# A change to a kernel

A Trainium2 kernel in Tile. Each change is traced through the code before it is run; then its result is given, and at the end why.

## The kernel

This version passes the check below. Parts that the changes do not touch are left out, as marked.

~~~python
from contextlib import ExitStack
import concourse.bass as bass
import concourse.tile as tile
from concourse import mybir
from concourse.masks import make_identity, make_upper_triangular
from concourse._compat import with_exitstack
F32 = mybir.dt.float32
I32 = mybir.dt.int32
AF = mybir.ActivationFunctionType
ALU = mybir.AluOpType
AX = mybir.AxisListType
PSUM = bass.MemoryType.PSUM
P = 128
BANK = 512
BS = 256
def over_middle(ap, n):
    return ap.unsqueeze(1).to_broadcast([ap.shape[0], n, ap.shape[1]])
def over_last(ap, n):
    return ap.unsqueeze(2).to_broadcast([ap.shape[0], ap.shape[1], n])
@with_exitstack
def conv_ssm_attn_moe_kernel(ctx: ExitStack, tc: tile.TileContext, a: dict, out: bass.AP):
    nc = tc.nc
    x = a["x"]
    NB, HH, WW, C = x.shape
    L = HH * WW
    DN = a["L0_conv_w_in"].shape[1]
    R = a["L0_conv_w_dt"].shape[0]
    NS = a["L0_conv_A_log"].shape[1]
    NE, _, HID = a["L1_ffn_w1"].shape
    NT = L // P
    NTA = NB * NT
    CK = C // P
    DK = DN // P
    HK = HID // P
    NHALF = L // BANK
    TPB = BANK // P
    ROWS = BANK // WW
    BT = BS // P
    NBLK = 2 * NB * L // BS + NE - 1
    assert 2 * NS == P
    xf = x.rearrange("b h w c -> (b h w) c")
    of = out.rearrange("b h w c -> (b h w) c")
    const = ctx.enter_context(tc.tile_pool(name="const", bufs=1))
    dram = ctx.enter_context(tc.tile_pool(name="dram", bufs=1, space=bass.MemoryType.DRAM))
    td = dram.tile([NB * L, C], F32, name="td")
    def rows(ap, b):
        return ap[b * L : (b + 1) * L, :].rearrange("(g p) c -> p g c", p=P)
    ident = const.tile([P, P], F32, name="ident")
    make_identity(nc, ident)
    eps5 = const.tile([P, 1], F32, name="eps5")
    nc.vector.memset(eps5, 1e-5)
# ... lines 52 to 57 left out
    def load_column(name, k, pool, lo=0):
        t = pool.tile([P, k], F32, name=f"{name.lower()}_col")
        with nc.allow_non_contiguous_dma(reason="small vectors, once"):
            nc.scalar.dma_start(
                out=t, in_=a[name][lo : lo + k * P].rearrange("(k p) -> p k", p=P)
            )
        return t
    def load_bcast(name, n, pool):
        t = pool.tile([P, n], F32, name=f"{name.lower()}_row")
        nc.scalar.dma_start(out=t, in_=a[name].partition_broadcast(P))
        return t
    def token_layernorm(pool, dst, src, n, tag):
        st = pool.tile([P, n, 6], F32, name="ln_stats", tag=tag + "st")
        mv = pool.tile([P, n, 2], F32, name="ln_mv", tag=tag + "mv")
        for i in range(n):
            nc.vector.bn_stats(st[:, i, :], src[:, i, :])
            nc.vector.bn_aggr(mv[:, i, :], st[:, i, :])
        rs = pool.tile([P, n], F32, name="ln_rs", tag=tag + "rs")
        nc.scalar.activation(rs, mv[:, :, 1], AF.Sqrt, bias=eps5)
        nc.vector.reciprocal(rs, rs)
        for i in range(n):
            nc.vector.tensor_scalar(
                dst[:, i, :], src[:, i, :], mv[:, i, 0:1], rs[:, i : i + 1],
                ALU.subtract, ALU.mult,
            )
    def transposed(psum, src, n, evacuate, tag):
        for ck in range(CK):
            for half in range(n // TPB):
                ps = psum.tile([P, BANK], F32, name="ps_t", tag=tag)
                for j in range(TPB):
                    nc.tensor.transpose(
                        ps[:, j * P : (j + 1) * P],
                        src[:, half * TPB + j, ck * P : (ck + 1) * P],
                        ident,
                    )
                evacuate(ck, half, ps)
    def blk(i, n=BANK):
# ... lines 95 to 100 stand in the diff
        b_in = load_column("L0_conv_b_in", DK, w0)
        cw = w0.tile([P, DK, 9], F32, name="cw")
        with nc.allow_non_contiguous_dma(reason="small, once"):
            for m in range(DK):
                nc.scalar.dma_start(
                    out=cw[:, m, :],
                    in_=a["L0_conv_conv_w"][:, :, 0, m * P : (m + 1) * P].rearrange(
                        "i j p -> p (i j)"
                    ),
# ... lines 110 to 118 stand in the diff
        dsk = load_column("L0_conv_D_skip", DK, w0)
        g2 = load_column("L0_conv_ln2_g", DK, w0)
# ... lines 121 to 379 stand in the diff
    xd = dram.tile([NB * L, C], F32, name="xd")
    yd = dram.tile([NBLK * BS, C], F32, name="yd")
    with tc.tile_pool(name="wa", bufs=1) as wa, tc.tile_pool(name="att", bufs=1) as att, \
            tc.tile_pool(name="sm", bufs=2) as sm, \
            tc.tile_pool(name="ps_b", bufs=2, space=PSUM) as ps_b, \
            tc.tile_pool(name="ps_k", bufs=1, space=PSUM) as ps_k:
        wqkv = load_rows("L1_attn_W_qkv", CK, 3 * C, wa)
        bqkv = load_bcast("L1_attn_b_qkv", 3 * C, wa)
        bv = load_column("L1_attn_b_qkv", CK, wa, lo=2 * C)
        wout = load_rows("L1_attn_W_out", CK, C, wa)
        bout = load_bcast("L1_attn_b_out", C, wa)
        wg = load_rows("L1_ffn_gate_w", CK, NE, wa)
        gb = load_bcast("L1_ffn_gate_b", NE, wa)
        iota = wa.tile([P, NE], F32, name="iota")
        nc.gpsimd.iota(
            iota, [[1, NE]], base=NE, channel_multiplier=0, allow_small_or_imprecise_dtypes=True
        )
        for b in range(NB):
            tb = att.tile([P, NT, C], F32, name="tb1", bufs=2)
            nc.sync.dma_start(out=tb, in_=rows(td, b))
            xh = att.tile([P, NT, C], F32, name="xh")
            token_layernorm(sm, xh, tb, NT, "ln2")
            xhT = att.tile([P, CK, L], F32, name="xhT")
            transposed(
                ps_b, xh, NT,
                lambda ck, half, ps: nc.scalar.copy(xhT[:, ck, blk(half)], ps), "pt",
            )
            v = att.tile([P, NT, C], F32, name="v")
            sqd = [att.tile([P, NT, C], F32, name="q2"), att.tile([P, NT, C], F32, name="k2")]
            mv = sm.tile([P, 2, NT, 2], F32, name="qk_mv")
            for i in range(NT):
                pqk = ps_b.tile([P, 2, C], F32, name="pqk")
                pv = ps_b.tile([P, C], F32, name="pvo", tag="pvo")
                for ck in range(CK):
                    nc.tensor.matmul(
                        pqk.rearrange("p s c -> p (s c)"), xhT[:, ck, blk(i, P)],
                        wqkv[:, ck, : 2 * C], start=(ck == 0), stop=(ck == CK - 1),
                    )
                for ck in range(CK):
                    nc.tensor.matmul(
                        pv, xhT[:, ck, blk(i, P)], wqkv[:, ck, 2 * C :],
                        start=(ck == 0), stop=(ck == CK - 1),
                    )
                nc.vector.tensor_tensor(v[:, i, :], pv, bqkv[:, 2 * C :], ALU.add)
                for s in range(2):
                    nc.vector.tensor_tensor(
                        sqd[s][:, i, :], pqk[:, s, :], bqkv[:, s * C : (s + 1) * C], ALU.add
                    )
                    st = sm.tile([P, 6], F32, name="qk_st")
                    nc.vector.bn_stats(st, sqd[s][:, i, :])
                    nc.vector.bn_aggr(mv[:, s, i, :], st)
            rs = sm.tile([P, 2, NT], F32, name="qk_rs")
            nc.vector.tensor_scalar(rs, mv[:, :, :, 1], float(C), 1e-7, ALU.mult, ALU.add)
            nc.vector.reciprocal(rs, rs)
            qs = sm.tile([P, NT], F32, name="q_ss")
            ksq = att.tile([P, NT, C], F32, name="ksq")
            for i in range(NT):
                for s in range(2):
                    t = sqd[s][:, i, :]
                    nc.vector.tensor_scalar(t, t, mv[:, s, i, 0:1], None, ALU.subtract)
                    nc.scalar.activation(t, t, AF.Square)
                    nc.vector.tensor_scalar(t, t, rs[:, s, i : i + 1], None, ALU.mult)
# ... lines 442 to 446 left out
            nc.scalar.activation(qs, qs, AF.Sqrt)
            nc.vector.tensor_scalar(qs, qs, 1e-12, None, ALU.max)
            nc.vector.reciprocal(qs, qs)
            for i in range(NT):
                nc.vector.tensor_scalar(
                    sqd[0][:, i, :], sqd[0][:, i, :], qs[:, i : i + 1], None, ALU.mult
                )
            kv = sm.tile([P, CK, C], F32, name="kv")
            for ck in range(CK):
                pkv = ps_k.tile([P, C], F32, name="pkv")
                pkn = ps_k.tile([P, 1], F32, name="pkn")
                for i in range(NT):
                    nc.tensor.matmul(
                        pkv, sqd[1][:, i, blk(ck, P)], v[:, i, :],
                        start=(i == 0), stop=(i == NT - 1),
                    )
                for i in range(NT):
                    nc.tensor.matmul(
                        pkn, ksq[:, i, blk(ck, P)], ones, start=(i == 0), stop=(i == NT - 1)
                    )
                nk = sm.tile([P, 1], F32, name="nk")
                nc.scalar.activation(nk, pkn, AF.Sqrt)
                nc.vector.tensor_scalar(nk, nk, 1e-12, None, ALU.max)
                nc.vector.reciprocal(nk, nk)
                nc.vector.tensor_scalar(
                    kv[:, ck, :], pkv, nk, 1.0 / float(L) ** 0.5, ALU.mult, ALU.mult
                )
            q2T = att.tile([P, CK, L], F32, name="q2T")
            transposed(
                ps_b, sqd[0], NT,
                lambda ck, half, ps: nc.scalar.copy(q2T[:, ck, blk(half)], ps), "pt",
            )
            aT = att.tile([P, CK, L], F32, name="aT")
            for m in range(CK):
                for half in range(NHALF):
                    pa = ps_b.tile([P, BANK], F32, name="pa", tag="pt")
                    for ck in range(CK):
                        nc.tensor.matmul(
                            pa, wqkv[:, ck, 2 * C + m * P : 2 * C + (m + 1) * P],
                            xhT[:, ck, blk(half)], start=(ck == 0), stop=False,
                        )
                    for ck in range(CK):
                        nc.tensor.matmul(
                            pa, kv[:, ck, blk(m, P)], q2T[:, ck, blk(half)],
                            start=False, stop=(ck == CK - 1),
                        )
                    nc.vector.tensor_scalar(
                        aT[:, m, blk(half)], pa, bv[:, m : m + 1], None, ALU.add
                    )
            for i in range(NT):
                po = ps_b.tile([P, C], F32, name="po1", tag="pvo")
                for m in range(CK):
                    nc.tensor.matmul(
                        po, aT[:, m, blk(i, P)], wout[:, m, :],
                        start=(m == 0), stop=(m == CK - 1),
                    )
                o = sm.tile([P, C], F32, name="o1")
                nc.vector.tensor_tensor(o, po, bout, ALU.add)
                nc.gpsimd.tensor_tensor(tb[:, i, :], tb[:, i, :], o, ALU.add)
            nc.sync.dma_start(out=rows(td, b), in_=tb)
            xe = att.tile([P, NT, C], F32, name="xe", tag="xh")
            token_layernorm(sm, xe, tb, NT, "ln3")
            nc.sync.dma_start(out=rows(xd, b), in_=xe)
            xeT = att.tile([P, CK, L], F32, name="xeT", tag="xhT")
            transposed(
                ps_b, xe, NT,
                lambda ck, half, ps: nc.scalar.copy(xeT[:, ck, blk(half)], ps), "pt",
            )
            pr = sm.tile([P, NT, NE], F32, name="pr")
            for i in range(NT):
                pg = ps_b.tile([P, NE], F32, name="pg", tag="pvo")
                for ck in range(CK):
                    nc.tensor.matmul(
                        pg, xeT[:, ck, blk(i, P)], wg[:, ck, :],
                        start=(ck == 0), stop=(ck == CK - 1),
                    )
                nc.vector.tensor_tensor(pr[:, i, :], pg, gb, ALU.add)
            m1 = sm.tile([P, NT], F32, name="m1")
            m2 = sm.tile([P, NT], F32, name="m2")
            nc.vector.tensor_reduce(m1, pr, AX.X, ALU.max)
            nc.vector.tensor_tensor(pr, pr, over_last(m1, NE), ALU.subtract)
            nc.scalar.activation(pr, pr, AF.Exp)
            nc.vector.tensor_reduce(m1, pr, AX.X, ALU.add)
            nc.vector.reciprocal(m1, m1)
            nc.vector.tensor_tensor(pr, pr, over_last(m1, NE), ALU.mult)
# ... lines 532 to 536 left out
            for k, top in enumerate((m1, m2)):
                nc.vector.tensor_reduce(top, rest, AX.X, ALU.max)
                nc.vector.tensor_tensor(cand, rest, over_last(top, NE), ALU.is_equal)
                nc.vector.scalar_tensor_tensor(
                    cand, cand, -float(NE), over_middle(iota, NT), ALU.mult, ALU.add
                )
                nc.vector.tensor_reduce(first, cand, AX.X, ALU.min)
                nc.vector.tensor_tensor(hot[k], cand, over_last(first, NE), ALU.is_equal)
                if k == 0:
                    nc.vector.scalar_tensor_tensor(
                        rest, hot[0], -2.0, rest, ALU.mult, ALU.add
# ... lines 548 to 558 left out
    with tc.tile_pool(name="rt", bufs=1) as rt, tc.tile_pool(name="rt2", bufs=3) as rt2, \
            tc.tile_pool(name="ps_r", bufs=1, space=PSUM) as ps_r:
# ... lines 561 to 575 left out
        before = rt.tile([P, P], F32, name="before")
        make_upper_triangular(nc, before, 1.0, diag=False)
# ... lines 578 to 586 left out
        flat = hot2.rearrange("p e g -> p (e g)")
        ptot = ps_r.tile([P, BANK], F32, name="ptot")
        nc.tensor.matmul(ptot, every, flat, start=True, stop=True)
        prank = ps_r.tile([P, BANK], F32, name="prank")
        nc.tensor.matmul(prank, before, flat, start=True, stop=True)
        run = rt.tile([P, NE, NTA], F32, name="run")
# ... lines 593 to 601 left out
        nb = rt.tile([P, NE], F32, name="nb")
# ... lines 603 to 649 left out
    with tc.tile_pool(name="wp", bufs=3) as wp, tc.tile_pool(name="ffn", bufs=2) as ffn, \
            tc.tile_pool(name="ps_x", bufs=2, space=PSUM) as ps_x, \
            tc.tile_pool(name="ps_h", bufs=3, space=PSUM) as ps_h, \
            tc.tile_pool(name="ps_f", bufs=2, space=PSUM) as ps_f:
        for i in range(NBLK):
# ... lines 655 to 670 left out
            xT = ffn.tile([P, CK, BS], F32, name="xT")
# ... lines 672 to 704 left out
    with tc.tile_pool(name="fin", bufs=6) as fin:
# ... lines 706 to 750 left out
~~~

## The check

Each version is built for the chip and then run in the instruction-level simulator with its race detector on. The run must end, and the outputs must be finite and agree with the reference within bounds. A version can fail by a data race, a semaphore race, a deadlock, NaN or inf, wrong values, a read of memory that it has not written, or a refusal by the build. The simulator fills memory that was never written with NaN and refuses most reads of bytes that still belong to an earlier tile. Tile gives a tile its slot at its first write; tiles of one tag take their slots in the order in which the code first writes them, while other ready work may be reordered; a deadlock over slots is found when the kernel is built.

## Change 1, to the kernel above

~~~diff
--- before.py
+++ after.py
@@ -95,6 +95,18 @@
         return slice(i * n, (i + 1) * n)
     with ExitStack() as l0:
         w0 = l0.enter_context(tc.tile_pool(name="w0", bufs=1))
+        acts = l0.enter_context(tc.tile_pool(name="acts0", bufs=2))
+        pre = l0.enter_context(tc.tile_pool(name="pre", bufs=1))
+        scanp = l0.enter_context(tc.tile_pool(name="scan", bufs=2))
+        ps_y = l0.enter_context(tc.tile_pool(name="ps_y", bufs=1, space=PSUM))
+        ps_w = l0.enter_context(tc.tile_pool(name="ps_w", bufs=3, space=PSUM))
+        dram0 = l0.enter_context(tc.tile_pool(name="dram0", bufs=3, space=bass.MemoryType.DRAM))
+        def bank():
+            return ps_w.tile([P, BANK], F32, name="ps", tag="ps")
+        def side_bank(alone):
+            if alone:
+                return bank()
+            return ps_w.tile([P, BANK], F32, name="bg", tag="bg", bufs=1)
         g1 = load_column("L0_conv_ln1_g", CK, w0)
         b1 = load_column("L0_conv_ln1_b", CK, w0)
         w_in = load_rows("L0_conv_w_in", CK, DN, w0)
@@ -110,9 +122,11 @@
                 )
         cb = load_column("L0_conv_conv_b", DK, w0)
         w_x = load_rows("L0_conv_w_x", DK, R + 2 * NS, w0)
-        w_dt = w0.tile([R, DN], F32, name="w_dt")
-        nc.sync.dma_start(out=w_dt, in_=a["L0_conv_w_dt"])
-        dtb = load_column("L0_conv_dt_bias", DK, w0)
+        w_dt = w0.tile([R + 1, DN], F32, name="w_dt")
+        nc.sync.dma_start(out=w_dt[:R, :], in_=a["L0_conv_w_dt"])
+        nc.sync.dma_start(out=w_dt[R : R + 1, :], in_=a["L0_conv_dt_bias"].rearrange("(o d) -> o d", o=1))
+        dtr = w0.tile([R + 1, BANK], F32, name="dtr")
+        nc.vector.memset(dtr, 1.0)
         A = load_rows("L0_conv_A_log", DK, NS, w0)
         nc.scalar.activation(A, A, AF.Exp)
         nc.vector.tensor_scalar(A, A, -1.0, None, ALU.mult)
@@ -121,259 +135,451 @@
         b2 = load_column("L0_conv_ln2_b", DK, w0)
         w_o = load_rows("L0_conv_w_out", DK, C, w0)
         b_o = load_bcast("L0_conv_b_out", C, w0)
+        pbi = bank()
+        for m in range(DK):
+            for ck in range(CK):
+                nc.tensor.matmul(
+                    pbi[:, m : m + 1], w_in[:, ck, blk(m, P)], b1[:, ck : ck + 1],
+                    start=(ck == 0), stop=(ck == CK - 1),
+                )
+        nc.vector.tensor_tensor(b_in, pbi[:, :DK], b_in, ALU.add)
+        for ck in range(CK):
+            nc.vector.tensor_scalar(
+                w_in[:, ck, :], w_in[:, ck, :], g1[:, ck : ck + 1], None, ALU.mult
+            )
+        b2w = pre.tile([P, DK, P], F32, name="b2w", tag="xT")
+        nc.vector.tensor_copy(b2w, over_last(b2, P))
+        pbo = bank()
+        for m in range(DK):
+            nc.tensor.matmul(
+                pbo[:, :C], b2w[:, m, :], w_o[:, m, :], start=(m == 0), stop=(m == DK - 1)
+            )
+        nc.vector.tensor_tensor(b_o, pbo[:, :C], b_o, ALU.add)
+        for m in range(DK):
+            nc.vector.tensor_scalar(
+                w_o[:, m, :], w_o[:, m, :], g2[:, m : m + 1], None, ALU.mult
+            )
         diag = w0.tile([P, DK, 9, P], F32, name="diag")
+        diag_d = w0.tile([P, DK, P], F32, name="diag_d")
         for m in range(DK):
             for k in range(9):
                 nc.vector.tensor_scalar(
                     diag[:, m, k, :], ident, cw[:, m, k : k + 1], None, ALU.mult
                 )
+            nc.vector.tensor_scalar(diag_d[:, m, :], ident, dsk[:, m : m + 1], None, ALU.mult)
         pads = []
-        for k in range(2):
-            pad = w0.tile([P, HH + 2, WW + 2], F32, name=f"pad{k}")
+        for m in range(DK):
+            pad = w0.tile([P, HH + 2, WW + 2], F32, name=f"pad{m}")
             nc.vector.memset(pad, 0.0)
             pads.append(pad)
-        acts = l0.enter_context(tc.tile_pool(name="acts0", bufs=1))
-        pre = l0.enter_context(tc.tile_pool(name="pre", bufs=1))
-        scanp = l0.enter_context(tc.tile_pool(name="scan", bufs=2))
-        ps_y = l0.enter_context(tc.tile_pool(name="ps_y", bufs=1, space=PSUM))
-        ps_w = l0.enter_context(tc.tile_pool(name="ps_w", bufs=4, space=PSUM))
-        dram0 = l0.enter_context(tc.tile_pool(name="dram0", bufs=2, space=bass.MemoryType.DRAM))
-        def bank():
-            return ps_w.tile([P, BANK], F32, name="ps", tag="ps")
-        for b in range(NB):
-            tb = acts.tile([P, NT, C], F32, name="tb")
-            nc.sync.dma_start(out=tb, in_=rows(xf, b))
-            xg = acts.tile([P, DK, L], F32, name="xg")
-            dt = acts.tile([P, DK, L], F32, name="dt")
-            dtxT = acts.tile([P, NT, DN], F32, name="dtxT")
-            bT = acts.tile([P, NT, NS], F32, name="bT")
-            cd = dram0.tile([NS, L], F32, name="cd")
-            xn = pre.tile([P, NT, C], F32, name="xn", tag="xn")
-            token_layernorm(pre, xn, tb, NT, "ln1")
-            xT = pre.tile([P, CK, L], F32, name="xT", tag="xT")
-            def put_x(ck, half, ps):
+        units = [(b, seg) for b in range(NB) for seg in range(NHALF)]
+        made = {}
+        def inv_std(dst, var):
+            shape = [P, dst.shape[1]]
+            v = pre.tile(shape, F32, name="rs_v", bufs=2)
+            nc.vector.tensor_scalar(v, var, 1e-5, None, ALU.add)
+            g = pre.tile(shape, I32, name="rs_g", bufs=2)
+            nc.vector.tensor_single_scalar(g, v.bitcast(I32), 1, ALU.arith_shift_right)
+            nc.vector.tensor_scalar(
+                dst.bitcast(I32), g, -1.0, float(0x5F3759DF), ALU.mult, ALU.add
+            )
+            for _ in range(3):
+                q = pre.tile(shape, F32, name="rs_q", bufs=2)
+                nc.gpsimd.tensor_tensor(q, dst, dst, ALU.mult)
+                nc.gpsimd.tensor_tensor(q, q, v, ALU.mult)
+                nc.gpsimd.tensor_scalar(q, q, -0.5, 1.5, ALU.mult, ALU.add)
+                nc.gpsimd.tensor_tensor(dst, dst, q, ALU.mult)
+        def head(b, alone):
+            todo = []
+            def load(g):
+                t = pre.tile([P, TPB, C], F32, name="xt")
+                nc.sync.dma_start(out=t, in_=rows(xf, b)[:, blk(g, TPB), :])
+                made["xt"] = t
+                made["st"] = pre.tile([P, TPB, 6], F32, name="st1")
+                made["mv"] = pre.tile([P, TPB, 2], F32, name="mv1")
+            def stats(i):
+                nc.vector.bn_stats(made["st"][:, i, :], made["xt"][:, i, :])
+                nc.vector.bn_aggr(made["mv"][:, i, :], made["st"][:, i, :])
+            def scales():
+                made["rs"] = pre.tile([P, TPB], F32, name="rs1")
+                inv_std(made["rs"], made["mv"][:, :, 1])
+            def norm(i):
+                t = made["xt"][:, i, :]
+                eng = nc.vector if alone else nc.gpsimd
+                eng.tensor_scalar(
+                    t, t, made["mv"][:, i, 0:1], made["rs"][:, i : i + 1],
+                    ALU.subtract, ALU.mult,
+                )
+            def turned(ck):
+                ps = side_bank(alone)
+                for i in range(TPB):
+                    nc.tensor.transpose(
+                        ps[:, blk(i, P)], made["xt"][:, i, blk(ck, P)], ident
+                    )
+                made["bg"] = ps
+            def put(g, ck):
+                if g == 0 and ck == 0:
+                    made["xT"] = pre.tile([P, CK, L], F32, name="xT", tag="xT")
+                nc.scalar.copy(made["xT"][:, ck, blk(g)], made["bg"])
+            for g in range(NHALF):
+                todo.append((1, lambda g=g: load(g)))
+                for i in range(TPB):
+                    todo.append((4 if i == 0 else 1, lambda i=i: stats(i)))
+                todo.append((1, scales))
+                for i in range(TPB):
+                    todo.append((2 if i == 0 else 1, lambda i=i: norm(i)))
+                for ck in range(CK):
+                    todo.append((3, lambda ck=ck: turned(ck)))
+                    todo.append((1, lambda g=g, ck=ck: put(g, ck)))
+            todo.append((2, lambda: None))
+            return todo
+        def project(b, m, alone):
+            todo = []
+            def mult(half, ck):
+                if ck == 0:
+                    made["bg"] = side_bank(alone)
+                nc.tensor.matmul(
+                    made["bg"], w_in[:, ck, blk(m, P)], made["xT"][:, ck, blk(half)],
+                    start=(ck == 0), stop=(ck == CK - 1),
+                )
+            def put(half):
+                nc.vector.tensor_scalar(
+                    pads[m][:, 1 + half * ROWS : 1 + (half + 1) * ROWS, 1 : 1 + WW],
+                    made["bg"].rearrange("p (h w) -> p h w", w=WW),
+                    b_in[:, m : m + 1], None, ALU.add,
+                )
+            for half in range(NHALF):
+                for ck in range(CK):
+                    todo.append((1, lambda half=half, ck=ck: mult(half, ck)))
+                todo.append((2, lambda half=half: put(half)))
+            return todo
+        def before(u, alone):
+            b, half = units[u]
+            todo = []
+            def start():
+                made["xg", u] = acts.tile([P, DK, BANK], F32, name="xg", bufs=1)
+            def conv(m, k):
+                if k == 0:
+                    made["bg"] = side_bank(alone)
+                i, j = divmod(k, 3)
+                nc.tensor.matmul(
+                    made["bg"].rearrange("p (h w) -> p h w", w=WW), diag[:, m, k, :],
+                    pads[m][:, half * ROWS + i : (half + 1) * ROWS + i, j : j + WW],
+                    start=(k == 0), stop=(k == 8),
+                )
+            def put(m):
                 nc.scalar.activation(
-                    xT[:, ck, blk(half)], ps, AF.Identity,
-                    bias=b1[:, ck : ck + 1], scale=g1[:, ck : ck + 1],
-                )
-            transposed(ps_w, xn, NT, put_x, "ps")
+                    made["xg", u][:, m, :], made["bg"], AF.Identity, bias=cb[:, m : m + 1]
+                )
+            def gelu():
+                xg = made["xg", u]
+                nc.scalar.activation(xg, xg, AF.Gelu_apprx_tanh)
+            todo.append((1, start))
             for m in range(DK):
-                pad = pads[m % 2]
-                for half in range(NHALF):
-                    ps = bank()
-                    for ck in range(CK):
-                        nc.tensor.matmul(
-                            ps, w_in[:, ck, blk(m, P)], xT[:, ck, blk(half)],
-                            start=(ck == 0), stop=(ck == CK - 1),
-                        )
-                    nc.vector.tensor_scalar(
-                        pad[:, 1 + half * ROWS : 1 + (half + 1) * ROWS, 1 : 1 + WW],
-                        ps.rearrange("p (h w) -> p h w", w=WW),
-                        b_in[:, m : m + 1], None, ALU.add,
-                    )
-                for half in range(NHALF):
-                    ps = bank()
-                    for k in range(9):
-                        i, j = divmod(k, 3)
-                        nc.tensor.matmul(
-                            ps.rearrange("p (h w) -> p h w", w=WW),
-                            diag[:, m, k, :],
-                            pad[:, half * ROWS + i : (half + 1) * ROWS + i, j : j + WW],
-                            start=(k == 0), stop=(k == 8),
-                        )
-                    nc.scalar.activation(
-                        xg[:, m, blk(half)], ps, AF.Gelu_apprx_tanh, bias=cb[:, m : m + 1]
-                    )
-            dtr = pre.tile([R, L], F32, name="dtr")
-            bct = pre.tile([P, L], F32, name="bct", tag="ln")
-            for half in range(NHALF):
-                psb = bank()
-                psd = bank()
-                for m in range(DK):
-                    nc.tensor.matmul(
-                        psb, w_x[:, m, R:], xg[:, m, blk(half)],
-                        start=(m == 0), stop=(m == DK - 1),
-                    )
-                for m in range(DK):
-                    nc.tensor.matmul(
-                        psd[:R, :], w_x[:, m, :R], xg[:, m, blk(half)],
-                        start=(m == 0), stop=(m == DK - 1),
-                    )
-                nc.scalar.copy(dtr[:, blk(half)], psd[:R, :])
-                nc.vector.tensor_copy(bct[:, blk(half)], psb)
-            nc.sync.dma_start(out=cd, in_=bct[NS:, :])
-            for half in range(NHALF):
-                ps = bank()
+                for k in range(9):
+                    todo.append((1, lambda m=m, k=k: conv(m, k)))
+                todo.append((2, lambda m=m: put(m)))
+                todo.append((1, lambda: None))
+            todo.append((1, gelu))
+            def bc(m):
+                if m == 0:
+                    made["bg"] = side_bank(alone)
+                nc.tensor.matmul(
+                    made["bg"], w_x[:, m, R:], made["xg", u][:, m, :],
+                    start=(m == 0), stop=(m == DK - 1),
+                )
+            def put_bc():
+                t = pre.tile([P, BANK], F32, name="bct")
+                nc.vector.tensor_copy(t, made["bg"])
+                cd = dram0.tile([NS, BANK], F32, name="cd")
+                nc.sync.dma_start(out=cd, in_=t[NS:, :])
+                made["bct"], made["cd", u] = t, cd
+            def low(m):
+                if m == 0:
+                    made["bg"] = side_bank(alone)
+                nc.tensor.matmul(
+                    made["bg"][:R, :], w_x[:, m, :R], made["xg", u][:, m, :],
+                    start=(m == 0), stop=(m == DK - 1),
+                )
+            def put_low():
+                nc.scalar.copy(dtr[:R, :], made["bg"][:R, :])
+            def turn_bc():
+                made["bg"] = side_bank(alone)
                 for j in range(TPB):
                     nc.tensor.transpose(
-                        ps[:, blk(j, P)], bct[:, blk(half * TPB + j, P)], ident
-                    )
+                        made["bg"][:, blk(j, P)], made["bct"][:, blk(j, P)], ident
+                    )
+            def put_b():
+                t = acts.tile([P, TPB, NS], F32, name="bT")
                 nc.scalar.copy(
-                    bT[:, half * TPB : (half + 1) * TPB, :],
-                    ps.rearrange("p (j n) -> p j n", n=P)[:, :, :NS],
-                )
+                    t, made["bg"].rearrange("p (j n) -> p j n", n=P)[:, :, :NS]
+                )
+                made["bT", u] = t
             for m in range(DK):
-                z = pre.tile([P, L], F32, name="z", tag="xn")
-                for half in range(NHALF):
-                    ps = bank()
+                todo.append((4 if m == 0 else 1, lambda m=m: low(m)))
+            todo.append((2, put_low))
+            for m in range(DK):
+                todo.append((2 if m == 0 else 1, lambda m=m: bc(m)))
+            todo.append((2, put_bc))
+            todo.append((2, turn_bc))
+            todo.append((1, put_b))
+            def dt_raw(m):
+                if m == 0:
+                    made["dt", u] = acts.tile([P, DK, BANK], F32, name="dt")
+                    made["e"] = pre.tile([P, DK, BANK], F32, name="e")
+                made["bg"] = side_bank(alone)
+                nc.tensor.matmul(
+                    made["bg"], w_dt[:, blk(m, P)], dtr, start=True, stop=True
+                )
+            def put_dt(m):
+                dt = made["dt", u][:, m, :]
+                nc.vector.tensor_scalar(dt, made["bg"], 0.0, None, ALU.max)
+                nc.vector.scalar_tensor_tensor(
+                    made["e"][:, m, :], dt, -2.0, made["bg"], ALU.mult, ALU.add
+                )
+            def exp():
+                nc.scalar.activation(made["e"], made["e"], AF.Exp)
+            def log():
+                made["dtxT", u] = acts.tile([P, TPB, DN], F32, name="dtxT")
+                made["w"] = pre.tile([P, DK, BANK], F32, name="w", tag="xT")
+                nc.scalar.activation(made["dtxT", u], flat(made["e"]), AF.Ln, bias=1.0)
+            def flat(t):
+                return t.rearrange("p m t -> p (m t)").rearrange("p (j d) -> p j d", d=DN)
+            def off(k):
+                e, w = made["e"], made["w"]
+                s = slice(k * DK // 2, (k + 1) * DK // 2)
+                nc.vector.tensor_scalar(w[:, s, :], e[:, s, :], 1.0, 1.0, ALU.add, ALU.subtract)
+            def sum_up(m, k):
+                e, w, dt = (t[:, m, :] for t in (made["e"], made["w"], made["dt", u]))
+                if k == 0:
+                    nc.gpsimd.tensor_tensor(e, e, w, ALU.subtract)
+                elif k == 1:
+                    nc.gpsimd.tensor_tensor(e, e, made["dtxT", u][:, m, :], ALU.add)
+                elif k == 2:
+                    nc.gpsimd.tensor_tensor(dt, dt, e, ALU.add)
+                else:
+                    nc.gpsimd.tensor_tensor(e, dt, made["xg", u][:, m, :], ALU.mult)
+            def turn_dtx(m):
+                made["bg"] = side_bank(alone)
+                for j in range(TPB):
+                    nc.tensor.transpose(
+                        made["bg"][:, blk(j, P)], made["e"][:, m, blk(j, P)], ident
+                    )
+            def put_dtx(m):
+                nc.scalar.copy(
+                    made["dtxT", u][:, :, blk(m, P)],
+                    made["bg"].rearrange("p (j d) -> p j d", d=P),
+                )
+            for m in range(DK):
+                todo.append((2 if m == 0 else 1, lambda m=m: dt_raw(m)))
+                todo.append((2, lambda m=m: put_dt(m)))
+            todo.append((1, exp))
+            todo.append((2, log))
+            for k in range(2):
+                todo.append((1, lambda k=k: off(k)))
+            for k in range(4):
+                for m in range(DK):
+                    todo.append((1, lambda m=m, k=k: sum_up(m, k)))
+            for m in range(DK):
+                todo.append((3 if m == 0 else 1, lambda m=m: turn_dtx(m)))
+                todo.append((1, lambda m=m: put_dtx(m)))
+                todo.append((1, lambda: None))
+            return todo
+        def after(u, alone):
+            b, half = units[u]
+            todo = []
+            def load(j):
+                i = half * TPB + j
+                t = pre.tile([P, C], F32, name="xr", bufs=2)
+                nc.sync.dma_start(out=t, in_=rows(xf, b)[:, i, :])
+                made["xr", j] = t
+            def stats(j):
+                if j == 0:
+                    made["mv2"] = pre.tile([P, TPB, 2], F32, name="mv2")
+                st = pre.tile([P, 6], F32, name="st2")
+                nc.vector.bn_stats(st, made["ysb", u][:, j, :])
+                nc.vector.bn_aggr(made["mv2"][:, j, :], st)
+            def scales():
+                made["rs2"] = pre.tile([P, TPB], F32, name="rs2")
+                inv_std(made["rs2"], made["mv2"][:, :, 1])
+            def norm(j):
+                y = made["ysb", u][:, j, :]
+                eng = nc.vector if alone else nc.gpsimd
+                eng.tensor_scalar(
+                    y, y, made["mv2"][:, j, 0:1], made["rs2"][:, j : j + 1],
+                    ALU.subtract, ALU.mult,
+                )
+            def residual(j):
+                nc.gpsimd.tensor_tensor(made["xr", j], made["xr", j], b_o, ALU.add)
+            def turned(j):
+                made["bg"] = side_bank(alone)
+                for m in range(DK):
+                    nc.tensor.transpose(
+                        made["bg"][:, blk(m, P)], made["ysb", u][:, j, blk(m, P)], ident
+                    )
+            def put(j):
+                t = pre.tile([P, DK, P], F32, name="yT", bufs=2)
+                nc.scalar.copy(t, made["bg"].rearrange("p (m t) -> p m t", m=DK))
+                made["yT"] = t
+            def mult(j, k):
+                if k == 0:
+                    made["bg"] = side_bank(alone)
+                for m in (2 * k, 2 * k + 1):
                     nc.tensor.matmul(
-                        ps, w_dt[:, blk(m, P)], dtr[:, blk(half)], start=True, stop=True
-                    )
-                    nc.vector.tensor_scalar(
-                        z[:, blk(half)], ps, dtb[:, m : m + 1], None, ALU.add
-                    )
-                e = pre.tile([P, L], F32, name="e", tag="xT")
-                nc.scalar.activation(e, z, AF.Abs)
-                nc.scalar.activation(e, e, AF.Exp, scale=-1.0)
-                ln = pre.tile([P, L], F32, name="ln", tag="ln")
-                nc.scalar.activation(ln, e, AF.Ln, bias=1.0)
-                u = pre.tile([P, L], F32, name="u", tag="u")
-                nc.vector.tensor_scalar(u, e, 1.0, 1.0, ALU.add, ALU.subtract)
-                nc.gpsimd.tensor_tensor(u, e, u, ALU.subtract)
-                nc.gpsimd.tensor_tensor(u, u, ln, ALU.add)
-                nc.vector.scalar_tensor_tensor(
-                    dt[:, m, :], z, 0.0, u, ALU.max, ALU.add
-                )
-                dtx = pre.tile([P, L], F32, name="dtx", tag="u")
-                nc.gpsimd.tensor_tensor(dtx, dt[:, m, :], xg[:, m, :], ALU.mult)
-                for half in range(NHALF):
-                    ps = bank()
-                    for j in range(TPB):
-                        nc.tensor.transpose(
-                            ps[:, blk(j, P)], dtx[:, blk(half * TPB + j, P)], ident
-                        )
-                    nc.scalar.copy(
-                        dtxT[:, half * TPB : (half + 1) * TPB, blk(m, P)],
-                        ps.rearrange("p (j d) -> p j d", d=P),
-                    )
-                nc.gpsimd.tensor_scalar(
-                    xg[:, m, :], xg[:, m, :], dsk[:, m : m + 1], None, ALU.mult
-                )
-            last = acts.tile([P, NS, DK], F32, name="last")
-            steps = [(seg, n) for seg in range(NHALF) for n in range(NS)]
-            made = {}
-            def fetch(s):
-                seg, n = steps[s]
-                t = scanp.tile([P, BANK], F32, name="cb_n", bufs=4)
-                nc.sync.dma_start(out=t, in_=cd[n, blk(seg)].partition_broadcast(P))
-                made["c", s] = t
-            def scale(s, j):
-                seg, n = steps[s]
-                i = seg * TPB + j
-                t = scanp.tile([P, DN], F32, name="bx", bufs=8)
-                nc.scalar.activation(t, dtxT[:, i, :], AF.Copy, scale=bT[:, i, n : n + 1])
-                made["bx", s, j] = t
-            def decay(s, m):
-                seg, n = steps[s]
-                t = scanp.tile([P, BANK], F32, name="da", bufs=6)
-                nc.scalar.activation(t, dt[:, m, blk(seg)], AF.Exp, scale=A[:, m, n : n + 1])
-                made["da", s, m] = t
-            def turn(s, m):
-                t = bank()
-                for j in range(TPB):
-                    nc.tensor.transpose(t[:, blk(j, P)], made["bx", s, j][:, blk(m, P)], ident)
-                made["dbx", s, m] = t
-            def scan(s, m):
-                seg, n = steps[s]
-                if m % 2 == 0:
-                    made["h", s] = scanp.tile([P, 2, BANK], F32, name="h", bufs=3)
-                h = made["h", s]
-                nc.vector.tensor_tensor_scan(
-                    h[:, m % 2, :], made.pop(("da", s, m)), made.pop(("dbx", s, m)),
-                    0.0 if seg == 0 else last[:, n, m : m + 1],
-                    ALU.mult, ALU.add,
-                )
-                if m % 2:
-                    if seg + 1 < NHALF:
-                        nc.vector.tensor_reduce(
-                            last[:, n, m - 1 : m + 1], h[:, :, BANK - 1 :], AX.X, ALU.add
-                        )
-                    hc = scanp.tile([P, 2, BANK], F32, name="hc", bufs=4)
-                    nc.gpsimd.tensor_tensor(hc, h, over_middle(made["c", s], 2), ALU.mult)
-                    made["hc", s, m // 2] = hc
-            def add_up(s, m):
-                seg, n = steps[s]
-                for j in range(TPB):
-                    nc.tensor.matmul(
-                        made["y", seg][j][:, blk(m, P)], made["hc", s, m // 2][:, m % 2, blk(j, P)],
-                        ident, is_transpose=True, start=False,
-                        stop=n == NS - 1 and m == DK - 1, skip_group_check=True,
-                    )
-            def open_sum(seg):
-                y = [ps_y.tile([P, DN], F32, name=f"y{j}", tag=f"y{j}") for j in range(TPB)]
-                made["y", seg] = y
-                for j in range(TPB):
-                    for m in range(DK):
-                        nc.tensor.matmul(
-                            y[j][:, blk(m, P)], xg[:, m, blk(seg * TPB + j, P)], ident,
-                            is_transpose=True, start=m == 0, stop=False, skip_group_check=True,
-                        )
-            def close_sum(seg):
-                ysb = acts.tile([P, TPB, DN], F32, name="ysb")
-                for j in range(TPB):
-                    eng = nc.scalar.copy if j % 2 else nc.vector.tensor_copy
-                    eng(ysb[:, j, :], made["y", seg][j])
-                made["ysb", seg] = ysb
-            with tc.manual_schedule():
-                for s in range(4):
-                    fetch(s)
-                for s in range(2):
-                    for j in range(TPB):
-                        scale(s, j)
-                for m in range(DK):
-                    decay(0, m)
-                open_sum(0)
-                for m in range(DK):
-                    turn(0, m)
-                for s in range(len(steps) + 1):
-                    for m in range(DK):
-                        if s + 2 < len(steps):
-                            scale(s + 2, m)
-                        if s + 1 < len(steps):
-                            decay(s + 1, m)
-                        if s < len(steps):
-                            scan(s, m)
-                        if s + 1 < len(steps):
-                            turn(s + 1, m)
-                        if s > 0:
-                            add_up(s - 1, m)
-                    if s > 0 and steps[s - 1][1] == NS - 1:
-                        seg = steps[s - 1][0]
-                        close_sum(seg)
-                        if seg + 1 < NHALF:
-                            open_sum(seg + 1)
-                    if s + 4 < len(steps):
-                        fetch(s + 4)
-            for i in range(NT):
-                yi = made["ysb", i // TPB][:, i % TPB, :]
-                st = pre.tile([P, 6], F32, name="st2", bufs=2)
-                mv = pre.tile([P, 2], F32, name="mv2", bufs=2)
-                nc.vector.bn_stats(st, yi)
-                nc.vector.bn_aggr(mv, st)
-                rs = pre.tile([P, 1], F32, name="rs2", bufs=2)
-                nc.scalar.activation(rs, mv[:, 1:2], AF.Sqrt, bias=eps5)
-                nc.vector.reciprocal(rs, rs)
-                yn = pre.tile([P, DN], F32, name="yn", tag="ln")
-                nc.vector.tensor_scalar(yn, yi, mv[:, 0:1], rs, ALU.subtract, ALU.mult)
-                ps = bank()
-                for m in range(DK):
-                    nc.tensor.transpose(ps[:, blk(m, P)], yn[:, blk(m, P)], ident)
-                yT = pre.tile([P, DK, P], F32, name="yT", tag="u")
-                for m in range(DK):
-                    nc.scalar.activation(
-                        yT[:, m, :], ps[:, blk(m, P)], AF.Identity,
-                        bias=b2[:, m : m + 1], scale=g2[:, m : m + 1],
-                    )
-                po = bank()
-                for m in range(DK):
-                    nc.tensor.matmul(
-                        po[:, :C], yT[:, m, :], w_o[:, m, :],
+                        made["bg"][:, :C], made["yT"][:, m, :], w_o[:, m, :],
                         start=(m == 0), stop=(m == DK - 1),
                     )
-                o = pre.tile([P, C], F32, name="o_sb", bufs=2)
-                nc.vector.tensor_tensor(o, po[:, :C], b_o, ALU.add)
-                nc.gpsimd.tensor_tensor(tb[:, i, :], tb[:, i, :], o, ALU.add)
-            nc.sync.dma_start(out=rows(td, b), in_=tb)
+            def add(j):
+                i = half * TPB + j
+                nc.vector.tensor_tensor(made["xr", j], made["bg"][:, :C], made["xr", j], ALU.add)
+                nc.sync.dma_start(out=rows(td, b)[:, i, :], in_=made["xr", j])
+            for j in range(TPB):
+                todo.append((1, lambda j=j: stats(j)))
+            todo.append((1, scales))
+            todo.append((1, lambda: load(0)))
+            for j in range(TPB):
+                if j + 1 < TPB:
+                    todo.append((0, lambda j=j: load(j + 1)))
+                todo.append((1, lambda j=j: norm(j)))
+                todo.append((1, lambda j=j: residual(j)))
+                todo.append((3, lambda j=j: turned(j)))
+                todo.append((1, lambda j=j: put(j)))
+                todo.append((2, lambda j=j: mult(j, 0)))
+                todo.append((1, lambda j=j: mult(j, 1)))
+                todo.append((2, lambda j=j: add(j)))
+            todo.append((1, lambda: None))
+            return todo
+        for todo in (
+            head(0, True), *(project(0, m, True) for m in range(DK)), before(0, True)
+        ):
+            for _, piece in todo:
+                piece()
+        steps = [(u, n) for u in range(len(units)) for n in range(NS)]
+        last = {}
+        def fetch(s):
+            u, n = steps[s]
+            t = scanp.tile([P, BANK], F32, name="cb_n", bufs=4)
+            nc.sync.dma_start(out=t, in_=made["cd", u][n, :].partition_broadcast(P))
+            made["c", s] = t
+        def scale(s, j):
+            u, n = steps[s]
+            t = scanp.tile([P, DN], F32, name="bx", bufs=8)
+            nc.scalar.activation(
+                t, made["dtxT", u][:, j, :], AF.Copy, scale=made["bT", u][:, j, n : n + 1]
+            )
+            made["bx", s, j] = t
+        def decay(s, m):
+            u, n = steps[s]
+            t = scanp.tile([P, BANK], F32, name="da", bufs=6)
+            nc.scalar.activation(t, made["dt", u][:, m, :], AF.Exp, scale=A[:, m, n : n + 1])
+            made["da", s, m] = t
+        def turn(s, m):
+            t = bank()
+            for j in range(TPB):
+                nc.tensor.transpose(t[:, blk(j, P)], made["bx", s, j][:, blk(m, P)], ident)
+            made["dbx", s, m] = t
+        def scan(s, m):
+            u, n = steps[s]
+            b, seg = units[u]
+            if m % 2 == 0:
+                made["h", s] = scanp.tile([P, 2, BANK], F32, name="h", bufs=3)
+            if seg == 0 and n == 0 and m == 0:
+                last[b] = acts.tile([P, NS, DK], F32, name="last", bufs=1)
+            h = made["h", s]
+            nc.vector.tensor_tensor_scan(
+                h[:, m % 2, :], made.pop(("da", s, m)), made.pop(("dbx", s, m)),
+                0.0 if seg == 0 else last[b][:, n, m : m + 1],
+                ALU.mult, ALU.add,
+            )
+            if m % 2:
+                if seg + 1 < NHALF:
+                    nc.vector.tensor_reduce(
+                        last[b][:, n, m - 1 : m + 1], h[:, :, BANK - 1 :], AX.X, ALU.add
+                    )
+                hc = scanp.tile([P, 2, BANK], F32, name="hc", bufs=4)
+                nc.gpsimd.tensor_tensor(hc, h, over_middle(made["c", s], 2), ALU.mult)
+                made["hc", s, m // 2] = hc
+        def add_up(s, m):
+            u, n = steps[s]
+            if n == 0 and m == 0:
+                made["y", u] = [
+                    ps_y.tile([P, DN], F32, name=f"y{j}", tag=f"y{j}") for j in range(TPB)
+                ]
+            for j in range(TPB):
+                nc.tensor.matmul(
+                    made["y", u][j][:, blk(m, P)], made["hc", s, m // 2][:, m % 2, blk(j, P)],
+                    ident, is_transpose=True, start=n == 0 and m == 0,
+                    stop=n == NS - 1 and m == DK - 1, skip_group_check=True,
+                )
+        def skip(u, m):
+            for j in range(TPB):
+                nc.tensor.matmul(
+                    made["y", u][j][:, blk(m, P)], made["xg", u][:, m, blk(j, P)],
+                    diag_d[:, m, :], start=False, stop=False, skip_group_check=True,
+                )
+        def close_sum(u):
+            t = acts.tile([P, TPB, DN], F32, name="ysb", bufs=1)
+            for j in range(TPB):
+                eng = nc.scalar.copy if j % 2 else nc.vector.tensor_copy
+                eng(t[:, j, :], made["y", u][j])
+            made["ysb", u] = t
+        def beside(u):
+            b, seg = units[u]
+            todo = [(1, lambda m=m: skip(u, m)) for m in range(DK)]
+            if u + 1 < len(units):
+                nb = units[u + 1][0]
+                if seg:
+                    for m in range(DK // 2, DK):
+                        todo += project(nb, m, False)
+                todo += before(u + 1, False)
+            if seg == 0 and b + 1 < NB:
+                todo += head(b + 1, False)
+                for m in range(DK // 2):
+                    todo += project(b + 1, m, False)
+            if u > 0:
+                todo += after(u - 1, False)
+            return todo
+        SLOTS = NS * DK
+        FIRST, FINAL = 6, 4
+        with tc.manual_schedule():
+            n_all = len(steps) * DK
+            for s in range(4):
+                fetch(s)
+            for k in range(8):
+                scale(*divmod(k, DK))
+            for k in range(4):
+                decay(*divmod(k, DK))
+            for k in range(3):
+                turn(*divmod(k, DK))
+            todo, due, at = [], 0.0, 0
+            for k in range(n_all + 4):
+                u, at = divmod(k, SLOTS)
+                if k + 8 < n_all:
+                    scale(*divmod(k + 8, DK))
+                if k + 4 < n_all:
+                    decay(*divmod(k + 4, DK))
+                if k < n_all:
+                    scan(*divmod(k, DK))
+                if k + 3 < n_all:
+                    turn(*divmod(k + 3, DK))
+                if k >= 4:
+                    add_up(*divmod(k - 4, DK))
+                if at % DK == DK - 1 and k // DK + 4 < len(steps):
+                    fetch(k // DK + 4)
+                if k >= 4 and at == 3 and u > 0:
+                    close_sum(u - 1)
+                if u < len(units):
+                    if at == FIRST:
+                        todo = beside(u)
+                        total = sum(d for d, _ in todo)
+                        pace = (SLOTS - FIRST - FINAL) / total
+                        due = float(at)
+                    while todo and at >= due and at >= FIRST:
+                        todo.pop(0)[1]()
+                        due += todo[0][0] * pace if todo else 0
+        todo = after(len(units) - 1, True)
+        for _, piece in todo:
+            piece()
     l1 = ctx.enter_context(tc.tile_pool(name="l1", bufs=1))
     hots = [l1.tile([P, NTA, NE], F32, name=f"hots{k}") for k in range(2)]
     wts = l1.tile([P, 2, NTA], F32, name="wts")
~~~

### Trace

1. The diff, hunk by hunk.
- Pools move to the top of the block; `acts0` gets bufs=2, `ps_w` bufs=3, `dram0` bufs=3; `bank()` uses tag `ps`, `side_bank` uses tag `bg` with bufs=1.
- `w_dt` grows to R+1 rows with `dt_bias` in row R; `dtr` becomes one tile in `w0`, first set to 1.0; `dtb` goes.
- `ln1` and `ln2` affines are folded into `w_in`/`b_in` and `w_o`/`b_o`; `diag_d` is new; there is one pad per m.
- The per-batch loop becomes queues `head`, `project`, `before`, `after`, plus `inv_std`.
- The scan becomes one stream over units (b, half) inside `manual_schedule`, with `skip`, `close_sum` and `beside` paced over 256 slots.

2. Shapes. `scale(*divmod(k, DK))` uses m as j, so DK = TPB = 4 and DN = 512. NS = 64 gives SLOTS = 256. C = 256 gives CK = 2. The seg logic fits NHALF = 2, L = 1024.

3. PSUM count: y0..y3 take 4 banks, `ps` 3, `bg` 1, which is 8. It fits exactly.

4. SBUF, in bytes per partition, with R near 16.
- w0: 4096+2304+2048+2048+1024+4096+1024+18432+2048+18496 = 55616.
- acts: 8192+2048+16384+16384+1024+8192 = 52224.
- pre: 8192+4096+2048+8192+2048+4096 = 28672.
- scan: 8192+16384+12288+12288+16384 = 65536.
- The total is about 202 thousand. The old code by the same count takes about 207 thousand (42.3+68.6+30.7+65.5). The new small tiles stay under 1.5 KiB, so the new version is smaller than one that fits.

5. Folding. `pbi` reads raw `w_in` before the g1 multiply, and `pbo` reads raw `w_o` before the g2 multiply; both reads are traced first, so Tile orders the overwrites. In `pbi` each column opens with start and so clears the bank's bits. Does that spoil earlier columns? The Trainium skill's PSUM page says only bits are cleared, not data, and no earlier column accumulates further. Closed.

6. Bias row. `nc.vector.memset(dtr, 1.0)` writes all R+1 rows from partition 0; `put_low` rewrites only `dtr[:R, :]`. Row R therefore stays 1 and adds `dt_bias`. Softplus: dt = max(z,0), e = -2·max(z,0)+z = -|z|, then exp, Ln with bias 1, and the correction e-((e+1)-1). This equals the old formula. Each vector instruction has one PSUM input.

7. `dtxT` as Ln scratch. `log` writes it, `sum_up` k=1 reads it for every m, and the k=2 and k=3 passes come before `turn_dtx`/`put_dtx` overwrite it. The flat views match because 4×512 equals 4×512. `w` is fully written by the two `off` calls before `sum_up` k=0. Ordered.

8. `inv_std`. The int32 values pass through fp32 and lose some low bits of the seed. Three Newton steps from a 3% error reach fp32 accuracy, so that is harmless. The first write to the result goes through `dst.bitcast(I32)`, on the same bytes. GpSimd operands are all SBUF, among them `q`, `dst`, `xt`, `ysb`, `xr`, `b_o`, `e`.

9. Pacing. Weights: skip 4, before 117, head 46, project 8 each, after 51. Unit 0 totals 183, pace 246/183 = 1.34, so `before(1)` ends near slot 168. A seg=1 unit that prepares the next batch totals 188, and its `before` ends near 185. A middle seg=0 unit totals 234, pace 1.05. The first use of the next unit's `cd` is `fetch` at slot 243, and of `dtxT`/`bT` is `scale` at 248. Every producer is traced earlier. The last piece is due below 252, so no queue is cut off at the next FIRST.

10. Shared slots in `beside`. Could batch b+1 overwrite the pads of batch b? In seg 0, `before(u+1)` issues all convolutions of (b,1), and only then do `head` and `project(b+1, 0..1)` run; pads 2 and 3 are written in seg 1 before `before(b+1,0)`. Tag `xT`: `w` is finished before `head` makes `xT`, and the last two projections read `xT` before the next `w`. `xg` has one slot: `skip(u, m)` is first in the queue, before the next `put(0)`. Every `bg` tile has its reader before the next `side_bank`. Closed.

11. y banks. At slot 4 `add_up` opens each y bank with start at m=0; `skip` begins at slot 6 with start=False. `skip` m=3 runs at slot 9 or later, after `add_up` m=3 at slot 7. Blocks with clear bits are overwritten, those with set bits are added to, and the PSUM page notes that an fp32 transpose does set the bits. At slot 3 of the next unit the last `add_up` (k-4 = slot 255) precedes `close_sum`, and the new opening at slot 4 waits for its reads. The last trip, k = n_all+3, closes the last unit. `ysb` has one slot, and `after` of the earlier unit is issued by slot 252.

12. Scan rings. `ps`: 0..2 are filled, and `turn(k+3)` follows `scan(k)`, so three are live. `da`: at most 5 of 6. `hc`: made at 4s+1, read through 4s+5, reused at 4s+9. `cb_n`: `fetch` follows the odd scan. These all close in trace order.

13. `bx` has 8 slots. At k=0 `scale(8)` needs the slot of bx 0, which `turn(0,3)` still reads, and that turn is traced later in the same trip. Is this a cycle? ScalarE holds `scale(8)` until `turn(0,3)` ends. That turn, on TensorE, waits for a `ps` slot freed by `scan(0,0)` on VectorE. The scan needs da 0 and dbx 0, both issued before the loop. `decay(4)` stands behind `scale(8)`, but neither the scan nor the turn needs it. At k=4s the same holds: da 4s was issued four trips before, and earlier queue pieces depend only on earlier ScalarE work. It is a stall, not a cycle, provided `manual_schedule` fixes order per engine rather than globally; the printed lines do not settle that.

14. `last[b]` is filled for every n and m in seg 0 before seg 1 reads it, and the single slot passes on after the previous batch's scans. `after` reloads x into `xr` (2 slots), and `add(j-1)` is issued before `load(j+1)`. Row slices of `td` cover all tokens. The later local `before = rt.tile(...)` rebinds the name only after the last call of the function.

15. Weighing. Values, PSUM groups, space and lookahead close. The riskiest new access is the `bx` write in `scale(k + 8)`, closed by `scan(k)` standing before `turn(k + 3)` without needing any later ScalarE work. The forecast is a pass; a slot deadlock at build is the main alternative.

Verdict before the run: it passes the check (chance of passing: 72 in 100).

### Result

The version passed the check. It also gave the right result on a Trainium2 chip.

## Why change 1 passed

A near version was refused by the build:

~~~text
AssertionError: tensor_scalar on nc.gpsimd: op0=add and op1=pow must each be one of bypass, add, subtract, mult, max, min, is_equal, is_gt, is_ge, is_le, is_lt, the Pool engine's TENSOR_SCALAR op set (neuron-cc: NCC_IXCG966 "Instruction engine check failed (Pool)"; a bit-vector op pair is a Vector-engine-only form there, NCC_IBIR766). not_equal and the bit-vector ops run on nc.vector.tensor_scalar; divide, pow, mod and abs_max on neither engine's tensor_scalar
  line 446, in conv_ssm_attn_moe_kernel: piece()
  line 224, in <lambda>: todo.append((1, lambda g=g: stats(g)))
  line 194, in stats: inv_std(rs, mv[:, :, 1])
[cut]
~~~

From that version to this one (the hunks that bear on the fault; 6 others are left out):

~~~diff
--- before.py
+++ after.py
@@ -176,55 +176,60 @@
         made = {}
         def inv_std(dst, var):
-            nc.gpsimd.tensor_scalar(dst, var, 1e-5, -0.5, ALU.add, ALU.pow)
-        GP = 2
+            shape = [P, dst.shape[1]]
+            v = pre.tile(shape, F32, name="rs_v", bufs=2)
+            nc.vector.tensor_scalar(v, var, 1e-5, None, ALU.add)
+            g = pre.tile(shape, I32, name="rs_g", bufs=2)
+            nc.vector.tensor_single_scalar(g, v.bitcast(I32), 1, ALU.arith_shift_right)
+            nc.vector.tensor_scalar(
+                dst.bitcast(I32), g, -1.0, float(0x5F3759DF), ALU.mult, ALU.add
+            )
+            for _ in range(3):
+                q = pre.tile(shape, F32, name="rs_q", bufs=2)
+                nc.gpsimd.tensor_tensor(q, dst, dst, ALU.mult)
+                nc.gpsimd.tensor_tensor(q, q, v, ALU.mult)
+                nc.gpsimd.tensor_scalar(q, q, -0.5, 1.5, ALU.mult, ALU.add)
+                nc.gpsimd.tensor_tensor(dst, dst, q, ALU.mult)
         def head(b, alone):
             todo = []
             def load(g):
-                t = pre.tile([P, GP, C], F32, name="xt", bufs=2)
-                nc.sync.dma_start(out=t, in_=rows(xf, b)[:, g * GP : (g + 1) * GP, :])
-                made["xt", g] = t
-            def stats(g):
-                t = made["xt", g]
-                st = pre.tile([P, GP, 6], F32, name="st1")
-                mv = pre.tile([P, GP, 2], F32, name="mv1", bufs=2)
-                for i in range(GP):
-                    nc.vector.bn_stats(st[:, i, :], t[:, i, :])
-                    nc.vector.bn_aggr(mv[:, i, :], st[:, i, :])
-                rs = pre.tile([P, GP], F32, name="rs1", bufs=2)
-                inv_std(rs, mv[:, :, 1])
-                made["mv", g] = mv, rs
-            def norm(g, i):
-                t = made["xt", g]
-                mv, rs = made["mv", g]
+                t = pre.tile([P, TPB, C], F32, name="xt")
+                nc.sync.dma_start(out=t, in_=rows(xf, b)[:, blk(g, TPB), :])
+                made["xt"] = t
+                made["st"] = pre.tile([P, TPB, 6], F32, name="st1")
+                made["mv"] = pre.tile([P, TPB, 2], F32, name="mv1")
+            def stats(i):
+                nc.vector.bn_stats(made["st"][:, i, :], made["xt"][:, i, :])
+                nc.vector.bn_aggr(made["mv"][:, i, :], made["st"][:, i, :])
+            def scales():
+                made["rs"] = pre.tile([P, TPB], F32, name="rs1")
+                inv_std(made["rs"], made["mv"][:, :, 1])
+            def norm(i):
+                t = made["xt"][:, i, :]
                 eng = nc.vector if alone else nc.gpsimd
                 eng.tensor_scalar(
-                    t[:, i, :], t[:, i, :], mv[:, i, 0:1], rs[:, i : i + 1],
+                    t, t, made["mv"][:, i, 0:1], made["rs"][:, i : i + 1],
                     ALU.subtract, ALU.mult,
                 )
-            def turned(g):
+            def turned(ck):
                 ps = side_bank(alone)
+                for i in range(TPB):
+                    nc.tensor.transpose(
+                        ps[:, blk(i, P)], made["xt"][:, i, blk(ck, P)], ident
+                    )
+                made["bg"] = ps
+            def put(g, ck):
+                if g == 0 and ck == 0:
+                    made["xT"] = pre.tile([P, CK, L], F32, name="xT", tag="xT")
+                nc.scalar.copy(made["xT"][:, ck, blk(g)], made["bg"])
+            for g in range(NHALF):
+                todo.append((1, lambda g=g: load(g)))
+                for i in range(TPB):
+                    todo.append((4 if i == 0 else 1, lambda i=i: stats(i)))
+                todo.append((1, scales))
+                for i in range(TPB):
+                    todo.append((2 if i == 0 else 1, lambda i=i: norm(i)))
                 for ck in range(CK):
-                    for i in range(GP):
-                        nc.tensor.transpose(
-                            ps[:, blk(ck * GP + i, P)], made["xt", g][:, i, blk(ck, P)], ident
-                        )
-                made["bg"] = ps
-            def put(g):
-                if g == 0:
-                    made["xT"] = pre.tile([P, CK, L], F32, name="xT", tag="xT")
-                nc.scalar.copy(
-                    made["xT"][:, :, g * GP * P : (g + 1) * GP * P],
-                    made["bg"].rearrange("p (k t) -> p k t", k=CK),
-                )
-            for g in range(NT // GP):
-                if g == 0:
-                    todo.append((0, lambda: load(0)))
-                if g + 1 < NT // GP:
-                    todo.append((1, lambda g=g: load(g + 1)))
-                todo.append((1, lambda g=g: stats(g)))
-                for i in range(GP):
-                    todo.append((1, lambda g=g, i=i: norm(g, i)))
-                todo.append((3, lambda g=g: turned(g)))
-                todo.append((1, lambda g=g: put(g)))
+                    todo.append((3, lambda ck=ck: turned(ck)))
+                    todo.append((1, lambda g=g, ck=ck: put(g, ck)))
             todo.append((2, lambda: None))
             return todo
@@ -328,9 +333,8 @@
                 )
             def put_dt(m):
-                nc.vector.tensor_scalar(
-                    made["e"][:, m, :], made["bg"], 0.0, -1.0, ALU.abs_max, ALU.mult
-                )
-                nc.vector.tensor_scalar(
-                    made["dt", u][:, m, :], made["bg"], 0.0, None, ALU.max
+                dt = made["dt", u][:, m, :]
+                nc.vector.tensor_scalar(dt, made["bg"], 0.0, None, ALU.max)
+                nc.vector.scalar_tensor_tensor(
+                    made["e"][:, m, :], dt, -2.0, made["bg"], ALU.mult, ALU.add
                 )
             def exp():
~~~

The place where it could most easily have broken is `inv_std`. The near version wrote `nc.gpsimd.tensor_scalar(dst, var, 1e-5, -0.5, ALU.add, ALU.pow)`. The build refused it from `inv_std(rs, mv[:, :, 1])`: its message says that Pool's TENSOR_SCALAR takes only a listed op set, and that pow runs on neither engine's tensor_scalar. This op rule comes from the message, not from a skill page.

This version leaves only listed pairs on GpSimd: `ALU.mult, ALU.add` in the Newton loop, and `ALU.subtract, ALU.mult` in the norms. The shift `ALU.arith_shift_right` stands on `nc.vector`, where the message says bit-vector ops run. The seed and three Newton steps replace the power, with the 1e-5 added first.

The near version's `put_dt` also used `ALU.abs_max` on `nc.vector.tensor_scalar`. The message puts abs_max on neither engine, so a refusal there is likely next, but not run. Here `ALU.max`, then `scalar_tensor_tensor` with -2.0, `ALU.mult` and `ALU.add`, gives -|z|.

The `bx` ring holds as well: `scan(*divmod(k, DK))` needs no later ScalarE result, and it frees the `ps` slot for the `turn` that `scale(k + 8)` waits on.

The trace in hindsight. The forecast was right. Step 13 came nearest to deciding it: a wait over the `bx` slot that is a stall and not a cycle. The trace left one gap. Step 8 checked that the GpSimd operands lie in SBUF, and step 6 the softplus algebra, but neither tested the op pairs against what `tensor_scalar` accepts, which is where the near version was refused.

The recounts agree: 202048 bytes in step 4; weights 117, 46, 8 and 51, and totals 183, 188 and 234 in step 9.

Steps 2 and 4 rested on sizes inferred from the code and the kernel's name, since the input shapes are not printed, with R only near 16. The pass settles the doubt in step 13 about `manual_schedule`, and the precision judged in step 8.

To carry over. When a change moves arithmetic such as an inverse square root or an absolute value into `tensor_scalar`, check each op of the pair against the set that engine accepts, besides the memory of its operands.
